# A change to a kernel

A Trainium2 kernel in Tile for eight cores. Each change is traced through the code before it is run; then its result is given, and at the end why.

## The inputs

From the reference program:

~~~python
kernel_name = 'mk_rec_standalone_d1_rec_r8_242de6'
_drawn_inputs = setup_float32
def setup_float32(seed: int=0):
    np.random.seed(seed)
    _w = jnp.asarray
    def _rec_inputs():
        import jax
        import jax.numpy as jnp
        _rk = jax.random.key(0)
        r_x = -0.000718957 + 1.00057 * jax.random.normal(jax.random.fold_in(_rk, 1), (512, 40, 32), jnp.float32)
        return r_x
    r_x = _rec_inputs()
    def _L0_rec_setup():
        import jax, jax.numpy as jnp
        import numpy as np
        B, F0, D = (256, 40, 32)
        LAYER0, LAYER1 = (128, 128)
        key = jax.random.key(0)
        k1, k2, k3 = jax.random.split(key, 3)
        x = jax.random.normal(k1, (B, F0, D), dtype=jnp.float32)
        W0 = jax.random.normal(k2, (F0, F0, LAYER0), dtype=jnp.float32) * 0.05
        b0 = jnp.zeros((LAYER0,), dtype=jnp.float32)
        W1 = jax.random.normal(k3, (F0, LAYER0 // 2, LAYER1), dtype=jnp.float32) * 0.05
        b1 = jnp.zeros((LAYER1,), dtype=jnp.float32)
        return {'x': x, 'W0': W0, 'b0': b0, 'W1': W1, 'b1': b1}
    _L0_rec_all = _L0_rec_setup()
    _L0_rec_in = {k: v for k, v in _L0_rec_all.items() if k in ('W0', 'b0', 'W1', 'b1')}
    del _L0_rec_all
    return {'r_x': r_x, 'L0_rec_W0': _L0_rec_in['W0'], 'L0_rec_b0': _L0_rec_in['b0'], 'L0_rec_W1': _L0_rec_in['W1'], 'L0_rec_b1': _L0_rec_in['b1']}
def setup_float32(seed=0):
    import zlib
    import numpy as np
    out = dict(_drawn_inputs(seed))
    spreads = {'L0_rec_b0': (0.0, 0.312), 'L0_rec_b1': (0.0, 0.1)}
    factors = {}
    for name, (base, spread) in spreads.items():
        noise = np.random.default_rng([zlib.crc32(name.encode()), seed]).standard_normal(out[name].shape)
        drawn = base * np.exp(spread * noise) if base else spread * noise
        out[name] = jnp.asarray(drawn.astype(out[name].dtype))
    for name, factor in factors.items():
        out[name] = (out[name] * factor).astype(out[name].dtype)
    return out
def setup_inputs():
    return {k: jnp.asarray(v).astype(jnp.bfloat16) for k, v in setup_float32(0).items()}
~~~

## The kernel

This version passes the check below.

~~~python
from contextlib import ExitStack
import numpy as np
import ml_dtypes
from concourse import bass, mybir
BF = mybir.dt.bfloat16
F32 = mybir.dt.float32
ACTF = mybir.ActivationFunctionType
ALU = mybir.AluOpType
AX = mybir.AxisListType
F, D, R = 40, 32, 128
NB = 64
CHUNKS = [8, 16, 16, 16, 8]
STARTS = [sum(CHUNKS[:c]) for c in range(len(CHUNKS))]
SPREAD = "PPDDD"
ORDER = """
    S:00 S:01 q:00 q:01 S:02 q:02 S:03 q:03 S:10 S:11 q:10 L0:00 L0:01 L0:02 q:11 L0:03 S:12 r0:0 S:13 q:12 h:00
    R0:0 h:01 hc:00 L0:10 q:13 S:20 hc:01 S:21 q:20 L0:11 p:00 L0:12 p:01 q:21 S:22 p:02 L0:13 q:22 p:03 L1:00 S:23
    p:04 r0:1 L1:01 q:23 R0:1 L0:20 L0:21 h:10 h:11 hc:10 L0:22 hc:11 L0:23 L1:02 r0:2 p:10 S:30 S:31 q:30 L1:03
    p:11 L1:10 q:31 p:12 L0:30 L0:31 p:13 S:32 S:33 q:32 L1:11 p:14 q:33 L0:32 R0:2 L0:33 L1:12 r0:3 p:20 L1:13 p:21
    S:40 S:41 L1:04 q:40 R0:3 q:41 L1:14 p:22 r1:0 L0:40 r1:1 L0:41 R1:0 S:42 p:23 S:43 L1:20 q:42 q:43 p:24 L0:42
    L0:43 L1:21 r0:4 p:30 L1:22 p:31 L1:30 p:32 L1:31 p:33 L1:23 p:34 L1:32 p:40 L1:24 p:41 R0:4 L1:33 r1:2 p:42
    R1:1 L1:34 R1:2 L1:40 r1:3 L1:41 R1:3 L1:42 p:43 p:44 L1:43 L1:44 r1:4 R1:4
""".split()
NT = 7
KR = 120
GD = (1, 8, 15)
GN = (7, 7, 6)
def input_shard_spec():
    return {"r_x": (("core_a", "core_b", "hbm"), None, None)}
def _pairs():
    rows = {}
    for g in range(3):
        for t in range(GN[g]):
            for p in range(39):
                rows[t, 40 * g + p] = divmod(41 * p + GD[g] + t, 40)
    for i in range(F):
        rows[6, 80 + i] = (i, i)
    assert len({frozenset(r) for r in rows.values()}) == 820
    return rows
def _consts():
    sel = np.zeros((104, 4, 128), np.float32)
    cd = np.zeros((128, NT, 56), np.float32)
    for (t, p), (i, j) in _pairs().items():
        base = 64 * (t % 2)
        sel[base + i, t // 2, p] = 1.0
        sel[base + j, t // 2, p] = 1.0
        if i == j:
            cd[p, t, 16 + i] = 2.0
        else:
            cd[p, t, 16 + i] = -1.0
            cd[p, t, 16 + j] = -1.0
    for p in range(64, 80):
        cd[p, 6, p - 64] = 1.0
    selh = np.zeros((64, 4, 128), np.float32)
    for p in range(128):
        for J in range(4):
            selh[4 * (p % 16) + J, J, p] = 1.0
    ident = np.eye(128, dtype=np.float32)
    bf = ml_dtypes.bfloat16
    return (sel.astype(bf).reshape(104, -1),
            np.concatenate([cd.reshape(128, -1), ident], 1).astype(bf),
            selh.astype(bf).reshape(64, -1))
def _ap(t, offset, dims):
    return bass.AP(tensor=t.tensor, offset=t.offset + offset, ap=[list(d) for d in dims])
def kernel(tc, ins, outs):
    nc = tc.nc
    x, w0, b0, w1, b1 = (ins[k][:] for k in ("r_x", "L0_rec_W0", "L0_rec_b0", "L0_rec_W1", "L0_rec_b1"))
    w0_rows = w0.rearrange("i j s -> (i j) s")
    out = outs[0][:, :].rearrange("(r p) f -> p r f", r=8)
    c_sel, c_rest, c_selh = _consts()
    d_sel = nc.inline_tensor(c_sel, name="c_sel")
    d_rest = nc.inline_tensor(c_rest, name="c_rest")
    d_selh = nc.inline_tensor(c_selh, name="c_selh")
    NC = len(CHUNKS)
    ncol = [nb * D for nb in CHUNKS]
    colsl = [slice(s * D, (s + nb) * D) for s, nb in zip(STARTS, CHUNKS)]
    bsl = [slice(s, s + nb) for s, nb in zip(STARTS, CHUNKS)]
    rw = lambda r: r * R
    LO = 1386
    SCR = 2360 - LO
    with (
        tc.sbuf_pool(name="const", bufs=1) as cp,
        tc.sbuf_pool(name="work", bufs=2) as wp,
        tc.tile_pool(name="scr", bufs=1, space=bass.MemoryType.DRAM) as dp,
        tc.psum_pool(name="ps_a", bufs=2) as pa,
        tc.psum_pool(name="ps_b", bufs=1) as pb,
        tc.psum_pool(name="ps_c", bufs=2) as pc,
        ExitStack() as late,
    ):
        xd = [dp.tile([F, n], BF, name=f"xd{c}") for c, n in enumerate(ncol)]
        hd = [dp.tile([64, n], BF, name=f"hd{c}") for c, n in enumerate(ncol)]
        wd = dp.tile([SCR, R], BF, name="wd")
        sel = cp.tile([104, 4, 128], BF, name="sel")
        rest = cp.tile([128, NT * 56 + 128], BF, name="rest")
        cd = rest[:, 0:NT * 56].rearrange("p (t m) -> p t m", t=NT)
        ident = rest[:, NT * 56:]
        selh = cp.tile([64, 4, 128], BF, name="selh")
        xt = [cp.tile([104, n], BF, name=f"xt{c}") for c, n in enumerate((*ncol[:3], sum(ncol[3:])))]
        wn = cp.tile([KR, NT, 128], BF, name="wn")
        wt = cp.tile([KR, NT, 128], BF, name="wt")
        v = cp.tile([KR, NT, 128], BF, name="v")
        w1s = [cp.tile([128, 4, 128], BF, name=f"w1s{i}") for i in range(5)]
        bias_b = cp.tile([128, 2], BF, name="bias_b")
        bias = cp.tile([128, 2], F32, name="bias")
        xa = [cp.tile([128, 5, n], BF, name=f"xa{c}") for c, n in enumerate(ncol)]
        ysum0 = cp.tile([128, NB], BF, name="ysum0")
        ysum1 = cp.tile([128, NB], BF, name="ysum1")
        junk = cp.tile([128, 512], BF, name="junk")
        def xcols(c):
            return (xt[c], slice(0, ncol[c])) if c < 3 else (xt[3], slice(colsl[c].start - colsl[3].start, colsl[c].stop - colsl[3].start))
        late.enter_context(tc.manual_schedule())
        def load_x(e, t, b_lo, nb, part):
            e.dma_start(out=xt[t][part:part + F, :].rearrange("p (b d) -> p b d", d=D),
                        in_=_ap(x, b_lo * F * D, [[D, F], [F * D, nb], [1, D]]))
        def load_xd(e, c):
            e.dma_start(out=xd[c][:].rearrange("i (b d) -> i b d", d=D),
                        in_=_ap(x, STARTS[c] * F * D, [[D, F], [F * D, CHUNKS[c]], [1, D]]))
        def load_xa(e, c):
            e.dma_start(out=xa[c][:].rearrange("p i n -> p (i n)"),
                        in_=xd[c][:].rearrange("(a i) n -> a (i n)", i=5)[:, None, :].to_broadcast([8, 16, 5 * ncol[c]]))
        def upper(e, g):
            e.dma_start(out=wn[40 * g:40 * g + 39, 0:GN[g], :].rearrange("p t s -> p (t s)"),
                        in_=_ap(w0, rw(GD[g]), [[rw(41), 39], [1, rw(GN[g])]]))
        def lower(e, g):
            n = 40 - GD[g] - GN[g] + 1
            e.dma_start(out=wt[40 * g:40 * g + n, 0:GN[g], :],
                        in_=_ap(w0, rw(40 * GD[g]), [[rw(41), n], [rw(40), GN[g]], [1, R]]))
        def lower_wrapped(e, g):
            n = 40 - GD[g] - GN[g] + 1
            e.dma_start(out=wt[40 * g + n:40 * g + 39, 0:GN[g], :],
                        in_=_ap(wd[:], rw(40 * GD[g] + 41 * n - LO), [[rw(41), 39 - n], [rw(40), GN[g]], [1, R]]))
        def load_w1(e, i):
            e.dma_start(out=w1s[i][:].rearrange("p j s -> p (j s)"),
                        in_=_ap(w1, rw(64 * i), [[rw(320), 8], [rw(4), 16], [1, 4 * R]]))
        sp_, ac, po = nc.sync, nc.scalar, nc.gpsimd
        nc.vector.memset(wn[:], 0.0)
        nc.vector.memset(wt[:], 0.0)
        nc.vector.memset(junk[:], 0.0)
        sp_.dma_start(out=wd[1599 - LO:SCR, :], in_=w0_rows[0:SCR - 1599 + LO, :])
        ac.dma_start(out=wd[0:1599 - LO, :], in_=w0_rows[LO:1599, :])
        load_x(sp_, 0, 0, CHUNKS[0], 0)
        ac.dma_start(out=sel[:].rearrange("p t m -> p (t m)"), in_=d_sel[:, :])
        load_x(sp_, 0, 0, CHUNKS[0], 64)
        ac.dma_start(out=rest[:], in_=d_rest[:, :])
        upper(po, 0)
        upper(po, 1)
        upper(po, 2)
        po.dma_start(out=wn[80:120, 6, :], in_=_ap(w0, 0, [[rw(41), 40], [1, R]]))
        lower(sp_, 0)
        lower(po, 1)
        lower(po, 2)
        lower_wrapped(sp_, 0)
        lower_wrapped(sp_, 1)
        lower_wrapped(sp_, 2)
        load_xd(po, 0)
        load_x(sp_, 1, STARTS[1], CHUNKS[1], 0)
        load_x(sp_, 1, STARTS[1], CHUNKS[1], 64)
        sp_.dma_start(out=selh[:].rearrange("p j m -> p (j m)"), in_=d_selh[:, :])
        with nc.allow_non_contiguous_dma(reason="biases"):
            po.dma_start(out=bias_b[:, 0:1], in_=_ap(b0, 0, [[1, 128], [1, 1]]))
        load_xa(sp_, 0)
        load_w1(po, 0)
        load_x(sp_, 2, STARTS[2], CHUNKS[2], 0)
        load_x(sp_, 2, STARTS[2], CHUNKS[2], 64)
        load_w1(sp_, 1)
        load_xd(po, 1)
        load_w1(sp_, 2)
        load_w1(po, 3)
        load_w1(sp_, 4)
        load_xd(po, 2)
        load_xa(sp_, 1)
        with nc.allow_non_contiguous_dma(reason="biases"):
            po.dma_start(out=bias_b[:, 1:2], in_=_ap(b1, 0, [[1, 128], [1, 1]]))
        load_x(sp_, 3, STARTS[3], NB - STARTS[3], 0)
        load_x(sp_, 3, STARTS[3], NB - STARTS[3], 64)
        for c in range(3, NC):
            load_xd(po, c)
        for c in range(2, NC):
            load_xa(po, c)
        z, z1, r0, h0, h1, hr, sps = {}, {}, {}, {}, {}, {}, {}
        def sums(c, k):
            if k == 0:
                z[c] = wp.tile([128, NT, ncol[c]], BF, name="z", bufs=3)
            xs, cs = xcols(c)
            sps[c, k] = pa.tile([128, 2, 512], F32, name="sp", tag="sp")
            for t in range(2 * k, min(2 * k + 2, NT)):
                base = 64 * (t % 2)
                nc.tensor.matmul(sps[c, k][:, t % 2, :ncol[c]], lhsT=sel[base:base + F, k, :],
                                 rhs=xs[base:base + F, cs], start=True, stop=True)
        def squares(c, k):
            m = min(2, NT - 2 * k)
            nc.scalar.activation(z[c][:, 2 * k:2 * k + m, :], sps[c, k][:, 0:m, :ncol[c]], ACTF.Square)
        def layer0(c, k):
            if k == 0:
                h0[c] = pb.tile([128, 512], F32, name="h0", tag="h0")
            for t in range(2 * k, min(2 * k + 2, NT)):
                nc.tensor.matmul(h0[c][:, :ncol[c]], lhsT=v[:, t, :], rhs=z[c][0:KR, t, :], start=t == 0, stop=t == NT - 1)
        def relu0(c):
            r0[c] = wp.tile([128, ncol[c]], BF, name="r0", bufs=3)
            nc.scalar.activation(r0[c][:], h0[c][:, :ncol[c]], ACTF.Relu, bias=bias[:, 0:1], scale=0.5)
        def spread_mm(c, k):
            n = ncol[c]
            if k == 0:
                hr[c] = wp.tile([128, 4, n], BF, name="hr", bufs=3)
            if c == 0:
                ps = pc.tile([128, 2, n], F32, name="sph", tag="h1")[:]
            else:
                ps = pa.tile([128, 2, 512], F32, name="sp", tag="sp")[:, :, :n]
            sps[c, "h", k] = ps
            for q in range(2):
                nc.tensor.matmul(ps[:, q, :], lhsT=selh[:, 2 * k + q, :], rhs=r0[c][0:64, :], start=True, stop=True)
        def spread_cp(c, k, e):
            (e.copy if e is nc.scalar else e.tensor_copy)(hr[c][:, 2 * k:2 * k + 2, :], sps[c, "h", k])
        def spread_dma(c):
            hr[c] = wp.tile([128, 4, ncol[c]], BF, name="hr", bufs=3)
            nc.sync.dma_start(out=hd[c][:], in_=r0[c][0:64, :])
            nc.sync.dma_start(out=hr[c][:].rearrange("p j n -> p (j n)"),
                              in_=hd[c][:].rearrange("(b j) n -> b (j n)", j=4)[None, :, :].to_broadcast([8, 16, 4 * ncol[c]]))
        def reduce_d(dst, src):
            with nc.allow_low_precision("sums are accumulated in fp32 and rounded once"):
                nc.vector.tensor_reduce(dst, src.rearrange("p (b d) -> p b d", d=D), axis=AX.X, op=ALU.add)
        def red0(c):
            reduce_d(ysum0[64:128, bsl[c]], r0[c][64:128, :])
        def product(c, i):
            n = ncol[c]
            z1[c, i] = wp.tile([128, 4, n], BF, name="z1", bufs=8)
            nc.vector.tensor_mul(z1[c, i][:], hr[c][:], xa[c][:, i, None, :].to_broadcast([128, 4, n]))
        def layer1(c, i):
            n = ncol[c]
            if i == 0:
                h1[c] = pc.tile([128, 512], F32, name="h1", tag="h1")
            for J in range(4):
                nc.tensor.matmul(h1[c][:, :n], lhsT=w1s[i][:, J, :], rhs=z1[c, i][:, J, :], start=(i, J) == (0, 0), stop=(i, J) == (4, 3))
        def relu1(c):
            r0[c, 1] = wp.tile([128, ncol[c]], BF, name="r1")
            nc.scalar.activation(r0[c, 1][:], h1[c][:, :ncol[c]], ACTF.Relu, bias=bias[:, 1:2])
        def red1(c):
            reduce_d(ysum1[:, bsl[c]], r0[c, 1][:])
        def send(lo, hi, k):
            n = hi - lo
            yp = pb.tile([n, 192], F32, name="yp", tag="misc")
            nc.tensor.matmul(yp[:, 0:64], lhsT=ysum0[64:128, lo:hi], rhs=ident[64:128, 64:128], start=True, stop=True)
            nc.tensor.matmul(yp[:, 64:192], lhsT=ysum1[:, lo:hi], rhs=ident[:, :], start=True, stop=True)
            nc.vector.tensor_copy(mine[k][:], yp[:])
            cc.remote_dma_broadcast_einops(every[k][:], mine[k][:], remote_sem=cc.sems[k], repeat="R p f -> S p R f")
        def store(lo, hi, k):
            cc.wait_inc(cc.sems[k], 16, acquire=[every[k][:]])
            nc.sync.dma_start(out=out[lo:hi], in_=every[k][:])
        warm = pb.tile([128, 512], F32, name="warm", tag="h0")
        def keep_warm(k):
            for _ in range(k):
                nc.tensor.matmul(warm[:], lhsT=junk[:, 0:128], rhs=junk[:], start=True, stop=True)
        keep_warm(6)
        dps = pb.tile([128, 128], F32, name="dps", tag="misc")
        nc.scalar.activation(junk[:, 0:1], junk[:, 1:2], ACTF.Square)
        def pair_weights():
            nc.vector.tensor_add(v[:], wn[:], wt[:])
            nc.vector.tensor_copy(bias[:, 0:1], bias_b[:, 0:1])
            for t in range(NT):
                nc.tensor.matmul(dps[64:120, :], lhsT=cd[0:KR, t, :], rhs=v[:, t, :], start=t == 0, stop=t == NT - 1)
            nc.vector.tensor_copy(v[64:120, 6, :], dps[64:120, :])
        def second_bias():
            nc.vector.tensor_copy(bias[:, 1:2], bias_b[:, 1:2])
        def start_h(c):
            relu0(c)
            if SPREAD[c] == "D":
                spread_dma(c)
        stages = {
            "S": sums, "q": squares, "L0": layer0, "r0": start_h, "h": spread_mm,
            "hc": lambda c, k: spread_cp(c, k, (nc.vector, nc.scalar)[k]),
            "p": product, "L1": layer1, "r1": relu1, "R0": red0, "R1": red1,
        }
        before = {"S:02": lambda: keep_warm(2), "L0:00": pair_weights, "r1:0": second_bias}
        last = STARTS[NC - 1]
        sent = False
        cc = None
        for n_done, item in enumerate(ORDER):
            name, at = item.split(":")
            at = [int(a) for a in at]
            if item == "p:20":
                every = [cp.tile([n, 8, 192], BF, name=f"every{n}") for n in (last, NB - last)]
                mine = [cp.tile([n, 192], BF, name=f"mine{n}") for n in (last, NB - last)]
                cc = late.enter_context(tc.collective(
                    replica_groups=[list(range(8))], shared_outs=[e[:] for e in every], sems=2))
            if item in before:
                before[item]()
            stages[name](*at)
            if not sent and name == "L1" and {f"R0:{NC - 2}", f"R1:{NC - 2}"} <= set(ORDER[:n_done]):
                send(0, last, 0)
                sent = True
        if not sent:
            send(0, last, 0)
        store(0, last, 0)
        send(last, NB, 1)
        store(last, NB, 1)
~~~

## The check

Each version is built for the chip and then run in the instruction-level simulator with its race detector on. The run must end, and the outputs must be finite and agree with the reference within bounds. A version can fail by a data race, a semaphore race, a deadlock, NaN or inf, wrong values, a read of memory that it has not written, or a refusal by the build. The simulator fills memory that was never written with NaN and refuses most reads of bytes that still belong to an earlier tile. Tile gives a tile its slot at its first write; tiles of one tag take their slots in the order in which the code first writes them, while other ready work may be reordered; a deadlock over slots is found when the kernel is built. The race detector takes semaphore waits and drains, with what follows from them, as order. Queue order serves between TensorE's matmuls and transposes, except in the row-tile case below; on another engine it does not order a compute instruction's write after an earlier compute instruction's read, whatever the distance. It also counts as data races, when nothing orders them, two engines on one PSUM bank and 32-partition quadrant, reads included; two matmuls from different row tiles of one tiling mode into one bank and quadrant; and two Pool instructions in which different Q7 cores both read or both write the same 16 partitions, the cores being counted from each operand's start partition. A wait on an engine's compute instruction covers its earlier compute instructions. Most reads of SBUF or PSUM bytes last written under another tensor's name are refused, padding included.

## Change 1, to the kernel above

~~~diff
--- before.py
+++ after.py
@@ -9,17 +9,17 @@
 AX = mybir.AxisListType
 F, D, R = 40, 32, 128
 NB = 64
-CHUNKS = [8, 16, 16, 16, 8]
+CHUNKS = [8, 8, 16, 16, 16]
 STARTS = [sum(CHUNKS[:c]) for c in range(len(CHUNKS))]
-SPREAD = "PPDDD"
+SPREAD = "PDDDD"
 ORDER = """
-    S:00 S:01 q:00 q:01 S:02 q:02 S:03 q:03 S:10 S:11 q:10 L0:00 L0:01 L0:02 q:11 L0:03 S:12 r0:0 S:13 q:12 h:00
-    R0:0 h:01 hc:00 L0:10 q:13 S:20 hc:01 S:21 q:20 L0:11 p:00 L0:12 p:01 q:21 S:22 p:02 L0:13 q:22 p:03 L1:00 S:23
-    p:04 r0:1 L1:01 q:23 R0:1 L0:20 L0:21 h:10 h:11 hc:10 L0:22 hc:11 L0:23 L1:02 r0:2 p:10 S:30 S:31 q:30 L1:03
-    p:11 L1:10 q:31 p:12 L0:30 L0:31 p:13 S:32 S:33 q:32 L1:11 p:14 q:33 L0:32 R0:2 L0:33 L1:12 r0:3 p:20 L1:13 p:21
-    S:40 S:41 L1:04 q:40 R0:3 q:41 L1:14 p:22 r1:0 L0:40 r1:1 L0:41 R1:0 S:42 p:23 S:43 L1:20 q:42 q:43 p:24 L0:42
-    L0:43 L1:21 r0:4 p:30 L1:22 p:31 L1:30 p:32 L1:31 p:33 L1:23 p:34 L1:32 p:40 L1:24 p:41 R0:4 L1:33 r1:2 p:42
-    R1:1 L1:34 R1:2 L1:40 r1:3 L1:41 R1:3 L1:42 p:43 p:44 L1:43 L1:44 r1:4 R1:4
+    S:00 S:01 q:00 q:01 S:02 q:02 S:03 q:03 S:10 S:11 q:10 L0:00 q:11 L0:01 L0:02 L0:03 S:12 r0:0 S:13 q:13 h:00
+    R0:0 q:12 h:01 S:20 hc:001 hc:012 L0:10 q:20 L0:11 L0:12 p:00 L0:13 S:21 r0:1 p:01 S:22 q:21 L1:00 p:02 L0:20
+    R0:1 q:22 S:23 p:03 L0:21 q:23 p:04 L0:22 L0:23 S:30 r0:2 S:31 L1:01 q:30 R0:2 L1:02 q:31 L1:03 L0:30 p:10 S:32
+    p:11 S:33 q:32 L0:31 p:12 L1:04 p:13 q:33 L0:32 p:14 r1:0 L0:33 R1:0 S:40 r0:3 S:41 L1:10 q:40 R0:3 L1:11 p:20
+    q:41 L1:12 L1:13 p:21 S:42 S:43 q:42 L0:40 p:22 L0:41 q:43 L0:42 p:23 L0:43 L1:14 r0:4 L1:20 p:24 r1:1 L1:21
+    R0:4 p:30 L1:22 p:31 L1:30 p:32 L1:23 p:33 L1:31 L1:32 p:34 L1:33 p:40 L1:24 p:41 L1:34 r1:2 p:42 L1:40 r1:3
+    R1:2 R1:3 L1:41 p:43 L1:42 p:44 L1:43 R1:1 L1:44 r1:4 R1:4
 """.split()
 NT = 7
 KR = 120
@@ -267,7 +267,7 @@
                 spread_dma(c)
         stages = {
             "S": sums, "q": squares, "L0": layer0, "r0": start_h, "h": spread_mm,
-            "hc": lambda c, k: spread_cp(c, k, (nc.vector, nc.scalar)[k]),
+            "hc": lambda c, k, e: spread_cp(c, k, (None, nc.scalar, nc.vector)[e]),
             "p": product, "L1": layer1, "r1": relu1, "R0": red0, "R1": red1,
         }
         before = {"S:02": lambda: keep_warm(2), "L0:00": pair_weights, "r1:0": second_bias}
~~~

### Trace

**Step 1. The diff, hunk by hunk.**
- `CHUNKS = [8, 8, 16, 16, 16]`: alters STARTS, ncol, the widths of `xt`, `xa`, `xd`, `hd`, `z`, `hr`, `r0`, `r1`, the ysum column ranges and the send split.
- `SPREAD = "PDDDD"`: chunk 1 now spreads through `hd[1]` by DMA, without the `sp` PSUM tiles.
- `ORDER`: a new sequence for all stages; touches tags `sp`, `h0`, `h1`, `z`, `r0`, `hr`, `z1`, `r1`, and the point of `send(0, last, 0)`.
- `"hc"` lambda: takes a third digit that picks the engine.

**Step 2. Sizes.** STARTS = 0, 8, 16, 32, 48, and ncol = 256, 256, 512, 512, 512. The four `xt` tiles have 256, 256, 512 and 1024 columns, 2048 in all, as before (256+512+512+768). The `xa` columns also total 2048. The matmuls are at most 512 columns wide, one bank. PSUM banks are `sp` 2×2, `h0` 1, `misc` 1, `h1` 2: eight. `last` = 48, so `yp` is [48, 192] and then [16, 192], 768 bytes per partition. The store ranges 0:48 and 48:64 cover all 64 rows. No space growth of note.

**Step 3. The hc lambda.** Items `hc:001` and `hc:012` give `at` = [0,0,1] and [0,1,2], so `spread_cp(0, 0, nc.scalar)` and `spread_cp(0, 1, nc.vector)`. ScalarE takes `e.copy`, VectorE `tensor_copy`. Both may read PSUM. The `None` entry is never picked. This hunk closes.

**Step 4. SPREAD.** No `h:1k` or `hc:1..` items remain, and `start_h(1)` runs `spread_dma(1)`, which writes `hd[1]` and then `hr[1]` before p:10. `hd[c]` exists for every c. In chunk 0, h:00 and h:01 both follow r0:0. All of chunk 1's bytes have a writer.

**Step 5. Tag `sp` (2 slots).** Does each new S tile find its slot's earlier reader already written? S:12 follows q:10 and S:13 follows q:11. S:20 has both q:12 and q:13 before it, in `q:13 h:00 R0:0 q:12 h:01 S:20`, where q:13 precedes q:12. S:21 has q:13, S:22 has q:20, and S:23 follows q:21. S:30 to S:43 have q:22, q:23, q:30, q:31, q:32, q:33, q:40 and q:41 before them. Nothing is stuck here.

**Step 6. Tags `h0`, `z`, `r0`, `hr`, `h1`.**
- `h0`, one slot: L0:10 after r0:0, L0:20 after r0:1, L0:30 after r0:2, L0:40 after r0:3.
- `z`, three slots: z[3] needs L0:03 and z[4] needs L0:13; both come earlier.
- `r0`, three slots: r0[3] needs R0:0 and h:01; r0[4] needs R0:1 and chunk 1's DMA; all earlier.
- `hr`, three slots: hr[3] at r0:3 needs p:04, hr[4] at r0:4 needs p:14; both earlier.
- `h1`, two slots: the two `sph` tiles first, then h1[0] after hc:001 and h1[1] after hc:012. L1:20 follows r1:0, L1:30 follows r1:1, L1:40 follows r1:2.

Each L0 item also follows its q item, for instance L0:12 after q:12.

**Step 7. Tag `z1` (8 slots).** The ninth tile, p:13, needs L1:00, which is earlier. p:23 is the fourteenth and needs L1:10, earlier. p:40, the twenty-first, needs L1:22, earlier. The last, p:44, needs L1:31, earlier. Eight slots suffice.

**Step 8. Tag `r1` (2 slots).** `relu1` does `r0[c, 1] = wp.tile([128, ncol[c]], BF, name="r1")` in a pool with `bufs=2`. The only reader is `red1`. By hand:
- r1:0 takes slot 0; `R1:0` follows at once.
- r1:1 takes slot 1, in `L1:20 p:24 r1:1 L1:21`. No R1:1 follows there.
- r1:2 takes slot 0, free after R1:0.
- r1:3 needs slot 1, held by chunk 1's tile until R1:1 has read it.

Where is R1:1? The tail reads `r1:3 R1:2 R1:3 L1:41 p:43 L1:42 p:44 L1:43 R1:1 L1:44 r1:4 R1:4`. Its single occurrence is after r1:3 and after R1:3. So r1:3 waits for an instruction written later. The old order had `r1:2 p:42 R1:1`, ahead of r1:3.

**Step 9. Could R1:1 run early and free the slot?** `late.enter_context(tc.manual_schedule())` is in force; its exact effect is not printed. If VectorE keeps the written order, R1:3 stands ahead of R1:1 and itself needs r1:3's output: a cycle.

If reordering were allowed, consider `send(0, last, 0)`. Its condition needs R0:3 and R1:3 in `ORDER[:n_done]`, first true with an L1 item at L1:41. There the matmul with `lhsT=ysum1[:, lo:hi]` reads columns 0:48. R1:1 writes `ysum1[:, 8:16]` and is written after that read, so it must wait for the matmul as a write after a read. The matmul reads columns 32:48, which R1:3 writes from r1:3's tile. The chain is r1:3 → R1:1 → send matmul → R1:3 → r1:3. Hoisting R1:1 is barred by its data as well.

**Step 10. A second fault at the same place.** The send at L1:41 reads columns 8:16 of `ysum1`, whose only writer, R1:1, comes later. Were the build to end, that matmul would read unwritten NaN bytes for rows 8 to 15. The reading happens only in the simulator, after the schedule exists.

**Step 11. Weighing.** Two faults come from the one misplaced item `R1:1`. The slot cycle on `r1` holds on every schedule and is a build-time matter, so it is expected first. The unwritten read of `ysum1` would come next. The forecast is a deadlock over slots.

Verdict before the run: it deadlocks (chance of passing: 2 in 100).

### Result

The version read memory that it had not written, or went out of bounds.

~~~text
concourse.bass_interp.WorkerFailure: Worker process crashed during simulation: 1 (exit code 1), 2 (exit code 1), 3 (exit code 1), 4 (exit code 1), 5 (exit code 1), 6 (exit code 1), 7 (exit code 1), 8 (exit code 1)
Worker 1 raised RuntimeError: Attempt to read data for sbuf tensor ysum1_145 (id: 29) accessed memory that's partially uninitialized
(The other workers' errors are in this exception's `raised`, and on stderr.)
~~~

## Trying a fix

Step 10 found this read: `ysum1` in worker 1's message is the operand that `send(0, last, 0)` reads at columns 0:48 after `L1:41`, with 8:16 unwritten. `R1:1` must precede that send; placed before `r1:3`, it also frees chunk 1's `r1` slot.

~~~diff
--- before.py
+++ after.py
@@ -19,6 +19,6 @@
     p:11 S:33 q:32 L0:31 p:12 L1:04 p:13 q:33 L0:32 p:14 r1:0 L0:33 R1:0 S:40 r0:3 S:41 L1:10 q:40 R0:3 L1:11 p:20
     q:41 L1:12 L1:13 p:21 S:42 S:43 q:42 L0:40 p:22 L0:41 q:43 L0:42 p:23 L0:43 L1:14 r0:4 L1:20 p:24 r1:1 L1:21
-    R0:4 p:30 L1:22 p:31 L1:30 p:32 L1:23 p:33 L1:31 L1:32 p:34 L1:33 p:40 L1:24 p:41 L1:34 r1:2 p:42 L1:40 r1:3
-    R1:2 R1:3 L1:41 p:43 L1:42 p:44 L1:43 R1:1 L1:44 r1:4 R1:4
+    R0:4 p:30 L1:22 p:31 L1:30 p:32 L1:23 p:33 L1:31 L1:32 p:34 L1:33 p:40 L1:24 p:41 L1:34 r1:2 p:42 R1:1 L1:40 r1:3
+    R1:2 R1:3 L1:41 p:43 L1:42 p:44 L1:43 L1:44 r1:4 R1:4
 """.split()
 NT = 7
~~~

With `R1:1` after `r1:1` and before `L1:41`, `R1:0` to `R1:3` write all of columns 0:48 before the first send, and `R1:4` writes 48:64 before the second. Every item still occurs once, and no tile grows. The moved reduction only releases its `r1` slot earlier. What remains is a fault beyond the first send, in the 48 and 16 row transfers that the crash may have hidden, which seems unlikely. Chance of passing: 90 in 100.

The patched version passed the check.

The run confirms that the patched version ends with every word of `ysum1` that the sends read written; it was not run on a chip. The patch cures the fault and gives up the late place of `R1:1`, now ahead of `R1:2`, `R1:3`, `p:43` and `p:44`. "only releases its `r1` slot earlier" is false: `R1:1` also writes `ysum1` columns 8:16 earlier. The gate still tests chunk 3 alone and could name all four chunks.

## Why change 1 failed

A read gets what the code has written before it: an instruction written later is held behind the read and cannot supply it. The gate `{f"R0:{NC - 2}", f"R1:{NC - 2}"}` stands for all earlier chunks only while `ORDER` keeps their reductions ahead of the first L1 item after chunk 3's. The first kernel had the same gate; its `R1:1 L1:34 R1:2`, ahead of `R1:3`, protected it.

A chip would be harmed: the code's order sends whatever lay in those columns as the last 128 of the 192 outputs in batch rows 8 to 15 of every core's slice; the first 64 come from `ysum0`, which is complete.

The trace in hindsight. Step 8 went wrong at "r1:3 needs slot 1, held by chunk 1's tile until R1:1 has read it". It assumed that the two `r1` slots rotate. If a new tile may take any slot that is free, r1:3 can use the one that `R1:2` releases. R1:2 is written after r1:3, but it runs on VectorE, needs only r1:2's output, and stands ahead of R1:3 there: `r1:3 R1:2 R1:3`. ScalarE can wait for it with no cycle. That reading is likely; the result shows only that the build produced a program.

On that reading both cycles of Step 9 fall, since their link r1:3 → R1:1 is false. R1:1 still waits for the send's matmul, but nothing that the matmul needs waits for R1:1 in return.

Step 10 had the real cause, with the right columns, and called it second. Step 11 expected the slot cycle first, as one that "holds on every schedule", and it did not stop the build. In the patched version R1:1 precedes r1:3, so chunk 1's slot, for which Step 8 has r1:3 wait, comes free even if the slots rotate.

To carry over. When a reordered schedule sends a range of a buffer filled in pieces, check that the gate covers every piece's writer, not just the last chunk's. Before claiming a slot deadlock, ask whether any slot of the tag can come free.
